# A change to a kernel

A Trainium2 kernel in Tile for eight cores. Each change is traced through the code before it is run; then its result is given, and at the end why.

## The inputs

From the reference program:

~~~python
kernel_name = 'mk_flamingo_gated_d1_seqx_r4_5069a5'
~~~

The reference program's inputs, by name, type and shape, before any split over the cores:

~~~text
x: bfloat16 [8, 512, 256]
ctx_1024: bfloat16 [8, 512, 256]
g_xattn: bfloat16 [1]
g_ffn: bfloat16 [1]
L0_xattn_Wq: bfloat16 [256, 256]
L0_xattn_Wkv: bfloat16 [32, 256]
L0_xattn_Wc: bfloat16 [256, 256]
L0_ffn_gate_w: bfloat16 [256, 8]
L0_ffn_w1: bfloat16 [8, 256, 1024]
L0_ffn_b1: bfloat16 [8, 1024]
L0_ffn_w2: bfloat16 [8, 1024, 256]
L0_ffn_b2: bfloat16 [8, 256]
~~~

## The kernel

This version passes the check below. Parts that the changes do not touch are left out, as marked.

~~~python
import contextlib
import concourse.bass as bass
import concourse.tile as tile
from concourse import mybir
from concourse.libnrt import PhysicalAddress
from concourse.replica_groups import get_dma_mask_from_physical, logical_to_physical_core_id
F32 = mybir.dt.float32
BF = mybir.dt.bfloat16
U32 = mybir.dt.uint32
AF = mybir.ActivationFunctionType
OP = mybir.AluOpType
AX = mybir.AxisListType
CAP = 96
EPS = 1e-5
BANKS = {"L": 3, "S": 2, "O": 2, "V": 1}
def input_shard_spec():
    b = ("core_a", "core_b", "hbm")
    return {"x": (b, None, None), "ctx_1024": (b, None, None)}
def kernel(tc, ins, outs):
    nc = tc.nc
    out = outs[0]
    V, A, G, T, S = nc.vector, nc.scalar, nc.gpsimd, nc.tensor, nc.sync
# ... lines 23 to 31 left out
    ):
        def sb(shape, dt, name, pool=act, **k):
            return pool.tile(shape, dt, name=name, **k)
        def pt(tag, shape, dt=F32, name=None):
            return ps.tile(shape, dt, name=name or ("p" + tag), tag=tag, bufs=BANKS[tag])
# ... lines 37 to 42 left out
        b1r = sb([64, 128], BF, "b1r")
        b2 = sb([8, 256], BF, "b2")
        gg = sb([128, 2], BF, "gg")
        tg = sb([128, 2], F32, "tg")
        tmp1 = sb([128, 1], F32, "tmp1")
        V.memset(tmp1[:], 0.0)
        cin = ins["ctx_1024"][0].rearrange("(p t) d -> p t d", t=4)
        S.dma_start(out=wq[:], in_=ins["L0_xattn_Wq"].rearrange("(k p) d -> p k d", p=128))
        A.dma_start(out=c_sb[:, 0:2, :], in_=cin[:, 0:2, :])
        S.dma_start(out=c_sb[:, 2:4, :], in_=cin[:, 2:4, :])
        A.dma_start(out=x_sb[:], in_=ins["x"][0].rearrange("(p t) d -> p t d", t=4))
        A.activation(tmp1[:], tmp1[:], AF.Exp)
        S.dma_start(out=wkv[:], in_=ins["L0_xattn_Wkv"][:, :])
        S.dma_start(out=wc[:], in_=ins["L0_xattn_Wc"].rearrange("(k p) d -> p k d", p=128))
        S.dma_start(out=gg[:, 0:1], in_=ins["g_xattn"][None, :].to_broadcast([128, 1]))
        S.dma_start(out=gg[:, 1:2], in_=ins["g_ffn"][None, :].to_broadcast([128, 1]))
        S.dma_start(out=gw[:], in_=ins["L0_ffn_gate_w"].rearrange("(k p) e -> p k e", p=128))
        S.dma_start(out=b1r[:], in_=ins["L0_ffn_b1"].rearrange("e (f p) -> (e f) p", p=128))
        S.dma_start(out=b2[:], in_=ins["L0_ffn_b2"][:, :])
# ... lines 62 to 70 left out
        ident = sb([128, 128], BF, "ident", cst)
        tri0 = sb([128, 128], BF, "tri0", cst)
        tri = sb([128, 128], BF, "tri", cst)
        onesb = sb([128, 128], BF, "onesb", cst)
# ... lines 75 to 78 left out
        G.affine_select(out=ident[:], in_=onesb[:], compare_op=OP.is_equal, fill=0.0, base=0,
                        pattern=[[-1, 128]], channel_multiplier=1)
        G.affine_select(out=tri0[:], in_=onesb[:], compare_op=OP.is_gt, fill=0.0, base=0,
                        pattern=[[1, 128]], channel_multiplier=-1)
        G.affine_select(out=tri[:], in_=tri0[:], compare_op=OP.not_equal, fill=-256.0, base=0,
                        pattern=[[-1, 128]], channel_multiplier=1)
        iota = sb([128, 256], BF, "iota", cst)
        G.iota(iota[:, 0:192], pattern=[[1, 192]], base=-256, channel_multiplier=0,
               allow_small_or_imprecise_dtypes=True)
        G.iota(iota[:, 192:256], pattern=[[1, 64]], base=-128, channel_multiplier=0,
               allow_small_or_imprecise_dtypes=True)
        iota8 = sb([128, 2, 2, 8], F32, "iota8", cst)
        G.iota(iota8[:], pattern=[[0, 4], [1, 8]], base=0, channel_multiplier=0,
               allow_small_or_imprecise_dtypes=True)
        hm = sb([128, 8], F32, "hm", cst)
        hmt = sb([128, 8], F32, "hmt", cst)
        G.affine_select(out=hmt[:], in_=onesf[:, 0:8], compare_op=OP.is_ge, fill=0.0, base=0,
                        pattern=[[-16, 8]], channel_multiplier=1)
        G.affine_select(out=hm[:], in_=hmt[:], compare_op=OP.is_ge, fill=0.0, base=15,
                        pattern=[[16, 8]], channel_multiplier=-1)
        nhalf = sb([128, 4], F32, "nhalf", cst)
        G.memset(nhalf[:], -0.5)
        v1 = sb([128, 34], BF, "v1")
        G.memset(v1[:], 0.0)
        idcs = []
        for hf in range(2):
            idc = sb([128, 272], BF, f"idc{hf}")
            G.tensor_copy(idc[:, 0:128], ident[:])
            G.tensor_copy(idc[:, 144:272], ident[:])
            idcs.append(idc)
        def rstd_of(mv, n, name):
            rs = sb([128, n], F32, name + "rs")
            ve = sb([128, n], F32, name + "ve")
            V.tensor_scalar(ve[:], mv[:, :, 1], EPS, None, op0=OP.add)
            G.tensor_tensor(rs[:], ve[:], nhalf[:, 0:n], op=OP.pow)
            return rs
        warm_ps = pt("V", [128, 512], name="warm")
        wsrc = sb([128, 512], BF, "wsrc", cst)
        V.memset(wsrc[:], 1.0)
        for i in range(6):
            T.matmul(warm_ps[:], lhsT=onesb[:], rhs=wsrc[:], start=True, stop=True)
        pid = nc.partition_id(engines=[mybir.EngineType.SP, mybir.EngineType.Pool])
        wqcs = [sb([128, 256], BF, f"wqc{k}") for k in range(2)]
        mvqs = [sb([128, 2], F32, f"mvq{k}") for k in range(2)]
        sts = [sb([128, 6], F32, "stq", wrk) for k in range(2)]
        for k in range(2):
            V.bn_stats(sts[k][:], wq[:, k, :])
        for k in range(2):
            V.bn_aggr(mvqs[k][:], sts[k][:])
        for k in range(2):
            V.tensor_scalar(wqcs[k][:], wq[:, k, :], mvqs[k][:, 0:1], None, op0=OP.subtract)
        def transposes(src, tag):
            ps2 = [pt(tag, [128, 512], BF, name="tr") for d in range(2)]
            for d in range(2):
                for t in range(4):
                    T.transpose(ps2[d][:, t * 128:(t + 1) * 128], src[:, t, d * 128:(d + 1) * 128], ident[:])
            return ps2
        cT_ps = transposes(c_sb, "S")
        w_ps = pt("L", [128, 2, 288], BF, name="wkvq")
        for d in range(2):
            T.transpose(w_ps[:, d, 256:288], wkv[:, d * 128:(d + 1) * 128], ident[0:32, 0:32])
        for k in range(2):
            for d in range(2):
                T.transpose(w_ps[:, d, k * 128:(k + 1) * 128], wq[:, k, d * 128:(d + 1) * 128], ident[:])
        xr_ps = transposes(x_sb, "L")
        cTs = [sb([128, 512], BF, f"cT{d}") for d in range(2)]
        A.copy(cTs[0][:], cT_ps[0][:])
        V.tensor_copy(cTs[1][:], cT_ps[1][:])
        wqT = sb([128, 2, 256], BF, "wqT")
        wkvT = sb([128, 2, 144], BF, "wkvT")
        A.copy(wqT[:], w_ps[:, :, 0:256])
        V.tensor_copy(wkvT[:, :, 0:128].rearrange("p k (r i) -> p k r i", r=8),
                      w_ps[:, :, None, 256:272].to_broadcast([128, 2, 8, 16]))
        V.tensor_copy(wkvT[:, :, 128:144], w_ps[:, :, 272:288])
        gks = [sb([128, 512], BF, f"gk{m}") for m in range(2)]
        xrs = [sb([128, 512], BF, f"xr{m}") for m in range(2)]
        g_ps = [pt("O", [128, 512]) for m in range(2)]
        mvs = [sb([128, 2, 2], F32, f"mv1_{hf}") for hf in range(2)]
        def stats1(t):
            st = sb([128, 6], F32, "st1", wrk)
            V.bn_stats(st[:], x_sb[:, t, :])
            V.bn_aggr(mvs[t // 2][:, t % 2, :], st[:])
        for m in range(2):
            for k in range(2):
                T.matmul(g_ps[m][:], lhsT=wqcs[k][:, m * 128:(m + 1) * 128], rhs=cTs[k][:], start=(k == 0), stop=(k == 1))
        A.copy(xrs[0][:], xr_ps[0][:])
        V.tensor_copy(xrs[1][:], xr_ps[1][:])
        A.copy(gks[0][:], g_ps[0][:])
        stats1(0)
        V.tensor_copy(gks[1][:], g_ps[1][:])
        rss = {}
        def rstd1(hf):
            rss[hf] = rstd_of(mvs[hf], 2, f"a{hf}")
        nmxs = [sb([128, 1], F32, f"nmx{t}") for t in range(4)]
        ssums = [sb([128, 3], F32, "ssum0"), sb([128, 1], F32, "ssum1")]
        sgns = [sb([128, 512], BF, f"sgn{t}") for t in range(4)]
        tiess = [sb([128, 3], F32, "ties0"), sb([128, 1], F32, "ties1")]
        rws = [sb([128, 3], BF, "rw0"), sb([128, 1], BF, "rw1")]
        scs = [pt("L", [128, 512], name="sc") for t in range(3)] + [pt("V", [128, 512], name="sc")]
        def score(t, k):
            T.matmul(scs[t][:], lhsT=xrs[k][:, t * 128:(t + 1) * 128], rhs=gks[k][:], start=(k == 0), stop=(k == 1))
        def sign(t):
            V.tensor_reduce(nmxs[t][:], scs[t][:], axis=AX.X, op=OP.max, negate=True)
            A.activation(sgns[t][:], scs[t][:], AF.Sign, bias=nmxs[t][:], accum_out=ssums[t // 3][:, t % 3:t % 3 + 1])
        def tie(c):
            V.tensor_scalar(tiess[c][:], ssums[c][:], 512.0, None, op0=OP.add)
            with nc.allow_low_precision("0/1 row weights"):
                V.reciprocal(rws[c][:], tiess[c][:])
        kp = sb([128, 4, 128], BF, "kp")
        vp = sb([128, 4, 16], F32, "vp")
        kv_pss = []
        def kvproj(jj):
            kv_ps = pt("S", [128, 2, 256])
            for j in range(2):
                jb = jj * 2 + j
                for k in range(2):
                    T.matmul(kv_ps[:, j, 0:144], lhsT=cTs[k][:, jb * 128:(jb + 1) * 128], rhs=wkvT[:, k, :],
                             start=(j == 0 and k == 0), stop=(j == 1 and k == 1), skip_group_check=True)
            kv_pss.append(kv_ps)
        xhs = [sb([128, 2, 256], BF, f"xh{hf}") for hf in range(2)]
        def normx(t):
            hf, c = divmod(t, 2)
            V.tensor_scalar(xhs[hf][:, c, :], x_sb[:, t, :], mvs[hf][:, c, 0:1], rss[hf][:, c:c + 1],
                            op0=OP.subtract, op1=OP.mult)
        xTs = [sb([128, 2, 256], BF, f"xT{hf}") for hf in range(2)]
        qTs = [sb([128, 2, 256], BF, f"qT{hf}") for hf in range(2)]
        xTp = {}
        def xtrans(hf):
            xTp[hf] = pt("S", [128, 2, 2, 128], BF)
            for t in range(2):
                for d in range(2):
                    T.transpose(xTp[hf][:, d, t, :], xhs[hf][:, t, d * 128:(d + 1) * 128], ident[:])
        def qproj(hf):
            q_ps = pt("S", [128, 2, 256])
            for m in range(2):
                for k in range(2):
                    T.matmul(q_ps[:, m, :], lhsT=wqT[:, k, m * 128:(m + 1) * 128], rhs=xTs[hf][:, k, :],
                             start=(m == 0 and k == 0), stop=(m == 1 and k == 1), skip_group_check=True)
            A.copy(qTs[hf][:], q_ps[:])
        wcT = sb([128, 2, 256], BF, "wcT")
        b1T = sb([128, 64], F32, "b1T")
        gwc = sb([128, 2, 8], BF, "gwc")
        htg = sb([128, 2], F32, "htg")
        score(0, 0)
        score(1, 0)
        kvproj(0)
        score(0, 1)
        score(1, 1)
        kvproj(1)
        score(2, 0)
        score(2, 1)
        score(3, 0)
        score(3, 1)
        stats1(1)
        rstd1(0)
        for jj in range(2):
            A.copy(kp[:, jj * 2:jj * 2 + 2, :], kv_pss[jj][:, :, 0:128])
            if jj == 0:
                sign(0)
        A.copy(vp[:, 0:2, :], kv_pss[0][:, :, 128:144])
        sign(1)
        A.copy(vp[:, 2:4, :], kv_pss[1][:, :, 128:144])
        sign(2)
        sign(3)
        normx(0)
        normx(1)
        tie(0)
        xtrans(0)
        V.tensor_copy(xTs[0][:], xTp[0][:].rearrange("p d t c -> p d (t c)"))
        tie(1)
        cn_ps = pt("L", [128, 4])
        def counts(t):
            rw = rws[t // 3][:, t % 3:t % 3 + 1]
            T.matmul(cn_ps[:], lhsT=onesb[:], rhs=rw.to_broadcast([128, 4]), start=(t == 0), stop=False,
                     skip_group_check=True)
            for j in range(4):
                T.matmul(cn_ps[:, j:j + 1], lhsT=sgns[t][:, j * 128:(j + 1) * 128], rhs=rw,
                         start=False, stop=(j == 3 and t == 3), skip_group_check=True)
        for t in range(3):
            counts(t)
        wcT_ps = pt("O", [128, 2, 256], BF)
        for k in range(2):
            for d in range(2):
                T.transpose(wcT_ps[:, d, k * 128:(k + 1) * 128], wc[:, k, d * 128:(d + 1) * 128], ident[:])
        counts(3)
        cnt = sb([128, 4], F32, "cnt")
        mskf = sb([128, 4], F32, "mskf")
        mskb = sb([128, 4], BF, "mskb")
        V.tensor_scalar(mskb[:], cn_ps[:], 1e-3, None, op0=OP.is_gt)
        A.activation(tg[:], gg[:], AF.Tanh)
        rk_ps = pt("L", [128, 4])
        T.matmul(rk_ps[:], lhsT=tri[:], rhs=mskb[:], start=True, stop=False, skip_group_check=True)
        for j in range(1, 4):
            T.matmul(rk_ps[:, j:4], lhsT=onesb[:], rhs=mskb[:, 0:4 - j], start=False, stop=(j == 3), skip_group_check=True)
        rk = sb([128, 4], F32, "rk")
        V.tensor_copy(rk[:], rk_ps[:])
        qproj(0)
        A.copy(cnt[:], cn_ps[:])
        G.tensor_copy(mskf[:], mskb[:])
        A.activation(wcT[:], wcT_ps[:], AF.Copy, scale=tg[:, 0:1])
        b1_ps = pt("O", [128, 64], BF)
        T.transpose(b1_ps[:], b1r[:], ident[0:64, 0:64])
        A.copy(b1T[:], b1_ps[:])
        Ps = [sb([128, 256], BF, f"P{j}") for j in range(4)]
        for j in range(4):
            V.tensor_scalar(Ps[j][:], iota[:], rk[:, j:j + 1], None, op0=OP.is_equal)
        kT_ps = pt("L", [128, 192])
        for j in range(4):
            T.matmul(kT_ps[:], lhsT=kp[:, j, :], rhs=Ps[j][:, 0:192], start=(j == 0), stop=(j == 3))
        kTb = sb([128, 320], BF, "kTb")
        ksts = [sb([128, 384], BF, f"kst{r}") for r in range(4)]
        def kmask(r):
            a, b = 2 * r, 2 * r + 1
            V.tensor_scalar(ksts[r][:, 0:192], kTb[:, 0:192], hm[:, a:a + 1], None, op0=OP.mult)
            V.tensor_scalar(ksts[r][:, 192:384], kTb[:, 128:320], hm[:, b:b + 1], None, op0=OP.mult)
        V.tensor_scalar(ksts[0][:, 0:192], kT_ps[:], hm[:, 0:1], None, op0=OP.mult)
        A.activation(ksts[0][:, 192:256], kT_ps[:, 128:192], AF.Copy, scale=hm[:, 1:2])
        A.activation(ksts[0][:, 256:384], kT_ps[:, 0:128], AF.Copy, scale=hm[:, 1:2])
        V.tensor_copy(kTb[:, 0:192], kT_ps[:])
        V.tensor_copy(kTb[:, 192:320], kTb[:, 0:128])
        for r in range(1, 4):
            kmask(r)
        vx = sb([128, 4, 17], BF, "vx")
        V.tensor_tensor(vx[:, :, 0:16], vp[:], cnt[:, :, None].to_broadcast([128, 4, 16]), op=OP.mult)
        V.tensor_copy(vx[:, :, 16], cnt[:])
        v0 = sb([128, 17], BF, "v0")
        def values():
            v_ps = pt("S", [128, 2, 17])
            for s in range(2):
                for j in range(4):
                    T.matmul(v_ps[:, s, :], lhsT=Ps[j][:, s * 128:(s + 1) * 128], rhs=vx[:, j, :],
                             start=(s == 0 and j == 0), stop=(s == 1 and j == 3), skip_group_check=True)
            V.tensor_copy(v0[:], v_ps[:, 0, :])
            V.tensor_copy(v1[0:64, 0:17], v_ps[0:64, 1, :])
            V.tensor_copy(v1[64:128, 17:34], v_ps[64:128, 1, :])
        def gates():
            gm_ps = pt("S", [128, 8])
            for k in range(2):
                T.matmul(gm_ps[:], lhsT=mean[:], rhs=gw[:, k, :], start=(k == 0), stop=(k == 1))
            V.tensor_tensor(gwc[:], gw[:], gm_ps[:, None, :].to_broadcast([128, 2, 8]), op=OP.subtract)
            V.tensor_scalar(htg[:, 0:1], tg[:, 1:2], 0.5, None, op0=OP.mult)
            V.tensor_scalar(htg[:, 1:2], tg[:, 1:2], -0.5, None, op0=OP.mult)
        o_bfs = [sb([128, 2, 2, 128], BF, f"o_bf{hf}") for hf in range(2)]
        oTs = [sb([128, 2, 2, 128], BF, f"oT{hf}") for hf in range(2)]
        opvs = {}
        exs = {}
        def qk(hf, m, g, i):
            q = qTs[hf][:, m, :]
            if i == 0:
                exs[hf, m, g] = sb([128, 6, 256], BF, "ex", wrk)
# ... lines 329 to 338 left out
            A.activation(ex[:, 2 * i:2 * i + 2, :], lg[:], AF.Exp, scale=0.25)
        def pv(hf, m, g):
            ex = exs[hf, m, g]
            if g == 0:
                opvs[hf, m] = pt("VO"[m], [128, 2, 8, 17], name="opv")
            opv = opvs[hf, m]
            for i in range(2):
                r = 2 * g + i
                for t in range(2):
                    tt = slice(t * 128, (t + 1) * 128)
                    dst = opv[:, t, 2 * r:2 * r + 2, :]
                    T.matmul(dst, lhsT=ex[:, 2 * i, tt], rhs=v1[:], start=(r == 0 and t == 0), stop=False,
                             skip_group_check=True)
                    T.matmul(dst[:, 0, :], lhsT=ex[:, 2 * i + 1, tt], rhs=v0[:], start=False, stop=False,
                             skip_group_check=True)
                    T.matmul(dst[:, 1, :], lhsT=ex[:, 4 + i, tt], rhs=v0[:], start=False, stop=(r == 3 and t == 1),
                             skip_group_check=True)
        def norm(hf, m):
            opv = opvs[hf, m]
            rec = sb([128, 2, 8], F32, "rec", wrk)
            V.reciprocal(rec[:], opv[:, :, :, 16])
            V.tensor_tensor(o_bfs[hf][:, m].rearrange("p t (h i) -> p t h i", h=8),
                            opv[:, :, :, 0:16], rec[:, :, :, None].to_broadcast([128, 2, 8, 16]), op=OP.mult)
        def otrans(hf, m):
            oT_ps = pt("S", [128, 2, 128], BF)
            for t in range(2):
                T.transpose(oT_ps[:, t, :], o_bfs[hf][:, m, t, :], ident[:])
            V.tensor_copy(oTs[hf][:, m], oT_ps[:])
        res = {}
        accs = {}
        def outproj(hf, d):
            if d == 0:
                accs[hf] = pt("O" if hf < 2 else "V", [128, 2, 256], name=f"acc{hf}")
                for t in range(2):
                    T.matmul(accs[hf][:, t, :], lhsT=ident[:], rhs=x_sb[:, hf % 2 * 2 + t, :], start=(t == 0), stop=False,
                             skip_group_check=True)
            for t in range(2):
                T.matmul(accs[hf][:, t, :], lhsT=oTs[hf][:, d, t, :], rhs=wcT[:, d, :], start=False, stop=False,
                         skip_group_check=True)
        R = {}
        def r_copy(hf):
            R[hf] = r = {}
            r["xw"] = xw = sb([128, 2, 256], BF, f"xw{hf}")
            V.tensor_copy(xw[:], accs[hf][:])
            r["mv"] = sb([128, 2, 2], F32, f"mv{hf}")
        def r_stats(hf, t):
            st = sb([128, 6], F32, "st2", wrk)
            V.bn_stats(st[:], accs[hf][:, t, :])
            V.bn_aggr(R[hf]["mv"][:, t, :], st[:])
        def r_trans(hf):
            r = R[hf]
            r["x2T_ps"] = x2T_ps = pt("S", [128, 2, 2, 128], BF)
            for t in range(2):
                for d in range(2):
                    T.transpose(x2T_ps[:, d, t, :], r["xw"][:, t, d * 128:(d + 1) * 128], ident[:])
        def r_evac(hf):
            r = R[hf]
            r["x2T"] = x2T = sb([128, 2, 2, 128], BF, f"x2T{hf}")
            V.tensor_copy(x2T[:], r["x2T_ps"][:])
        def r_rstd(hf):
            r = R[hf]
            r["rs"] = rstd_of(r["mv"], 2, f"b{hf}")
        def r_gate(hf):
            r = R[hf]
            gl_ps = pt("S", [128, 2, 8])
            for t in range(2):
                for d in range(2):
                    T.matmul(gl_ps[:, t, :], lhsT=r["x2T"][:, d, t, :], rhs=gwc[:, d, :], start=(t == 0 and d == 0),
                             stop=(t == 1 and d == 1), skip_group_check=True)
            gl = sb([128, 2, 8], F32, f"gl{hf}")
            V.tensor_copy(gl[:], gl_ps[:])
            mxs = [sb([128, 8], F32, f"mx{hf}{t}") for t in range(2)]
            ix = sb([128, 2, 8], U32, f"ix{hf}")
            for t in range(2):
                V.max(mxs[t][:], gl[:, t, :])
            for t in range(2):
                V.max_index(ix[:, t, :], mxs[t][:], gl[:, t, :])
            r["eq"] = eq = sb([128, 2, 2, 8], BF, f"eq{hf}")
            V.tensor_tensor(eq[:], iota8[:], ix[:, :, 0:2, None].to_broadcast([128, 2, 2, 8]), op=OP.is_equal)
            r["Mb"] = Mb = sb([128, 2, 8], BF, f"Mb{hf}")
            V.tensor_tensor(Mb[:], eq[:, :, 0], eq[:, :, 1], op=OP.add)
            df = sb([128, 2], F32, f"df{hf}")
            for t in range(2):
                V.tensor_scalar(df[:, t:t + 1], mxs[t][:, 0:1], mxs[t][:, 1:2], r["rs"][:, t:t + 1],
                                op0=OP.subtract, op1=OP.mult)
            r["df"] = df
        def r_x2(hf):
            r = R[hf]
            r["x2"] = x2 = sb([128, 2, 256], BF, f"x2{hf}")
            for t in range(2):
                V.tensor_scalar(x2[:, t, :], r["xw"][:, t, :], r["mv"][:, t, 0:1], r["rs"][:, t:t + 1],
                                op0=OP.subtract, op1=OP.mult)
        def r_pos(hf):
            r = R[hf]
            pos_ps = pt("S", [128, 2, 8])
            T.matmul(pos_ps[:], lhsT=tri[:], rhs=r["Mb"][:], start=True, stop=False, skip_group_check=True)
            T.matmul(pos_ps[:, 1, :], lhsT=onesb[:], rhs=r["Mb"][:, 0, :], start=False, stop=True, skip_group_check=True)
            pos = sb([128, 2, 8], F32, f"pos{hf}")
            V.tensor_copy(pos[:], pos_ps[:])
            res[hf] = (accs[hf], r["x2"], pos)
        def r_tanh(hf):
            r = R[hf]
            r["th"] = th = sb([128, 2], F32, f"th{hf}")
            A.activation(th[:], r["df"][:], AF.Tanh, scale=0.5)
        def r_weights(hf):
            r = R[hf]
            wt = sb([128, 2, 2], F32, f"wt{hf}")
            V.tensor_scalar(wt[:, :, 0], r["th"][:], htg[:, 0:1], htg[:, 0:1], op0=OP.mult, op1=OP.add)
            V.tensor_scalar(wt[:, :, 1], r["th"][:], htg[:, 1:2], htg[:, 0:1], op0=OP.mult, op1=OP.add)
            cw = sb([128, 2, 2, 8], F32, f"cw{hf}")
            V.tensor_tensor(cw[:], r["eq"][:], wt[:, :, :, None].to_broadcast([128, 2, 2, 8]), op=OP.mult)
            cb = idcs[hf][:, 128:144].rearrange("p (t e) -> p t e", t=2)
            V.tensor_tensor(cb, cw[:, :, 0], cw[:, :, 1], op=OP.add)
        def r_bias1(hf):
            cT2_ps = pt("S", [8, 2, 128], BF)
            for t in range(2):
                T.transpose(cT2_ps[:, t, :], idcs[hf][:, 128 + 8 * t:136 + 8 * t], ident[:])
            R[hf]["cT2"] = cT2 = sb([8, 2, 128], BF, f"cT2{hf}")
            V.tensor_copy(cT2[:], cT2_ps[:])
        def r_bias2(hf):
            for t in range(2):
                T.matmul(accs[hf][:, t, :], lhsT=R[hf]["cT2"][:, t, :], rhs=b2[:], start=False, stop=False,
                         skip_group_check=True)
        xes, hs, pws, ys, wss = {}, {}, {}, {}, {}
        Pes = {}
        def onehot(i):
            hf, e = divmod(i, 8)
            pos = res[hf][2]
            Pes[i] = sb([128, 2, CAP], BF, "Pe", wrk)
            for t in range(2):
                V.tensor_scalar(Pes[i][:, t, :], iota[:, 0:CAP], pos[:, t, e:e + 1], None, op0=OP.is_equal)
        def dispatch(i):
            hf, e = divmod(i, 8)
            x2 = res[hf][1]
            xe_ps = pt("S", [128, 2, CAP])
            for d in range(2):
                for t in range(2):
                    T.matmul(xe_ps[:, d, :], lhsT=x2[:, t, d * 128:(d + 1) * 128], rhs=Pes[i][:, t, :],
                             start=(d == 0 and t == 0), stop=(d == 1 and t == 1), skip_group_check=True)
            xe = sb([128, 2, CAP], BF, "xe", wrk)
            V.tensor_copy(xe[:], xe_ps[:])
            xes[i] = xe
        def up(i, g):
            e = i % 8
            if g == 0:
                hs[i] = sb([128, 8, CAP], BF, "h", wrk)
            h = hs[i]
            h_ps = pt("L", [128, 4, CAP])
            for f4 in range(4):
                f = g * 4 + f4
                for k in range(2):
                    T.matmul(h_ps[:, f4, :], lhsT=w1s[e][:, k, f * 128:(f + 1) * 128], rhs=xes[i][:, k, :],
                             start=(f4 == 0 and k == 0), stop=(f4 == 3 and k == 1), skip_group_check=True)
            for f4 in range(4):
                f = g * 4 + f4
                A.activation(h[:, f, :], h_ps[:, f4, :], AF.Gelu, bias=b1T[:, e * 8 + f:e * 8 + f + 1])
        def slots(i):
            hf, e = divmod(i, 8)
            idc = idcs[hf]
            pT_ps = pt("S", [CAP, 264])
            T.matmul(pT_ps[:, 0:136], lhsT=Pes[i][:, 0, :], rhs=idc[:, 0:136], start=True, stop=False, skip_group_check=True)
            T.matmul(pT_ps[:, 128:264], lhsT=Pes[i][:, 1, :], rhs=idc[:, 136:272], start=False, stop=True, skip_group_check=True)
            pw = sb([CAP, 264], BF, "pw", wrk)
            ws = sb([CAP, 1], F32, "ws", wrk)
            V.tensor_copy(pw[:], pT_ps[:])
            V.tensor_copy(ws[:], pT_ps[:, 128 + e:129 + e])
            pws[i], wss[i] = pw, ws
        def down(i):
            e = i % 8
            y_ps = pt("V", [CAP, 256])
            for f in range(8):
                T.matmul(y_ps[:], lhsT=hs[i][:, f, :], rhs=w2s[e][:, f, :], start=(f == 0), stop=(f == 7))
            y = sb([CAP, 256], BF, "y", wrk)
            V.tensor_scalar(y[:], y_ps[:], wss[i][:, 0:1], None, op0=OP.mult)
            ys[i] = y
        def combine(i):
            hf, e = divmod(i, 8)
            acc = res[hf][0]
            for t in range(2):
                T.matmul(acc[:, t, :], lhsT=pws[i][:, t * 136:t * 136 + 128], rhs=ys[i][:], start=False,
                         stop=(e == 7 and t == 1), skip_group_check=True)
        everys = [sb([128, 8, 256], BF, f"every{t}") for t in range(4)]
        out4 = out.rearrange("b (p t) d -> p b t d", t=4)
        def finish_half(hf, source):
            mines = [sb([128, 256], BF, "mine", min4) for t in range(2)]
            for t in range(2):
                V.tensor_copy(mines[t][:], source[:, t, :])
            for arm in tc.SwitchCoreId([mybir.EngineType.Pool]):
                rank = arm.logical % 8
                base = arm.logical - rank
                root = logical_to_physical_core_id(base, arm.node_id_4)
                pa = PhysicalAddress.from_phys(root, node_id=arm.node_id_4)
                masks = [get_dma_mask_from_physical(logical_to_physical_core_id(base + r, arm.node_id_4), root)
                         for r in range(8)]
                total = sum(bin(m).count("1") for m in masks)
                for t in range(2):
                    cc.remote_dma(everys[2 * hf + t][:, rank], mines[t][:], remote_sem=cc.sems[2 * hf + t], pid=pa.pnc,
                                  routing_id=pa.rid, dma_engine_mask=masks[rank])
            with tc.If(pid == 0):
                for t in (2 * hf, 2 * hf + 1):
                    cc.wait_inc(cc.sems[t], total, acquire=[everys[t][:]])
                    S.dma_start(out=out4[:, :, t, :], in_=everys[t][:])
        totals = []
        bd = sb([128, 128], BF, "bd", cst)
        thr = sb([128, 11], F32, "thr", cst)
        vios = sb([128, 2, 11], BF, "vios")
        bad = sb([1, 1], mybir.dt.int32, "bad")
        kmax = sb([128, 1], F32, "kmax")
        qms = [sb([128, 2], F32, f"qm{hf}") for hf in range(2)]
        bprs = [sb([128, 2], BF, f"bpr{hf}") for hf in range(2)]
        def check_consts():
            G.tensor_copy(bd[:].rearrange("p (h i) -> p h i", h=8), hm[:, :, None].to_broadcast([128, 8, 16]))
            G.memset(thr[:, 0:2], 240.0)
            G.memset(thr[:, 2:10], CAP + 0.5)
            G.memset(thr[:, 10:11], 192.5)
        def check_bound(hf):
            if hf == 0:
                V.tensor_reduce(kmax[:], kTb[:, 0:192], axis=AX.X, op=OP.max, apply_absolute_value=True)
            V.tensor_reduce(qms[hf][:], qTs[hf][:], axis=AX.X, op=OP.max, apply_absolute_value=True)
            V.tensor_scalar(bprs[hf][:], qms[hf][:], kmax[:, 0:1], None, op0=OP.mult)
        def check_half(hf):
            c_ps = pt("S", [128, 11])
            T.matmul(c_ps[:, 0:2], lhsT=bd[:], rhs=bprs[hf][:], start=True, stop=False, skip_group_check=True)
            for t in range(2):
                T.matmul(c_ps[:, 2:10], lhsT=onesb[:], rhs=R[hf]["Mb"][:, t, :], start=False, stop=False, skip_group_check=True)
            for j in range(4):
                T.matmul(c_ps[:, 10:11], lhsT=onesb[:], rhs=mskb[:, j:j + 1], start=False, stop=(j == 3), skip_group_check=True)
            V.tensor_tensor(vios[:, hf, :], c_ps[:], thr[:], op=OP.is_gt)
        def check_all():
            v_ps = pt("S", [1, 22])
            T.matmul(v_ps[:], lhsT=onesb[:, 0:1], rhs=vios[:], start=True, stop=True)
            badf = sb([1, 1], F32, "badf")
            V.tensor_reduce(badf[:], v_ps[:], axis=AX.X, op=OP.max)
            V.tensor_scalar(bad[:], badf[:], 1.0, None, op0=OP.min)
        def long_way():
            kT_ps = pt("L", [128, 512])
            for k in range(2):
                T.matmul(kT_ps[:], lhsT=wkvT[:, k, 0:128], rhs=cTs[k][:], start=(k == 0), stop=(k == 1))
            k8 = sb([128, 512], BF, "k8")
            V.tensor_copy(k8[:], kT_ps[:])
            nm_ps = pt("L", [128, 512])
            for j in range(4):
                mb = sb([128, 128], BF, "mb", lng)
                V.tensor_scalar(mb[:], onesb[:], mskf[:, j:j + 1], None, op0=OP.mult)
                T.matmul(nm_ps[:, j * 128:(j + 1) * 128], lhsT=mb[:], rhs=ident[:], start=(j == 0), stop=(j == 3),
                         skip_group_check=True)
            negm = sb([128, 512], F32, "negm")
            V.tensor_scalar(negm[:], nm_ps[:], 1.0, 1e30, op0=OP.subtract, op1=OP.mult)
            for hf in range(2):
                o_bfs.append(sb([128, 2, 2, 128], BF, f"o_long{hf}"))
                oTs.append(sb([128, 2, 2, 128], BF, f"oT_long{hf}"))
                idcs.append(sb([128, 272], BF, f"idc_long{hf}"))
            for h in range(8):
                kh = sb([128, 512], BF, "kh", lng)
                V.tensor_scalar(kh[:], k8[:], hm[:, h:h + 1], None, op0=OP.mult)
                for hf in range(2):
                    for m in range(2):
                        for t in range(2):
                            lg = pt("L", [128, 512])
                            T.matmul(lg[:], lhsT=qTs[hf][:, m, t * 128:(t + 1) * 128], rhs=kh[:], start=True, stop=True)
                            lm = sb([128, 512], F32, "lm", lng)
                            V.tensor_tensor(lm[:], lg[:], negm[:], op=OP.add)
                            nmx = sb([128, 1], F32, "lnmx", lng)
                            V.tensor_reduce(nmx[:], lm[:], axis=AX.X, op=OP.max, negate=True)
                            nm4 = sb([128, 1], F32, "lnm4", lng)
                            V.tensor_scalar(nm4[:], nmx[:], 0.25, None, op0=OP.mult)
                            p = sb([128, 512], BF, "lp", lng)
                            A.activation(p[:], lm[:], AF.Exp, scale=0.25, bias=nm4[:])
                            pT_ps = pt("S", [128, 4, 128], BF)
                            for j in range(4):
                                T.transpose(pT_ps[:, j, :], p[:, j * 128:(j + 1) * 128], ident[:])
                            pT = sb([128, 4, 128], BF, "lpT", lng)
                            V.tensor_copy(pT[:], pT_ps[:])
# ... lines 612 to 614 left out
                            rec = sb([128, 1], F32, "lrec", lng)
                            V.reciprocal(rec[:], po[:, 16:17])
                            V.tensor_scalar(o_bfs[2 + hf][:, m, t, h * 16:(h + 1) * 16], po[:, 0:16], rec[:, 0:1], None,
                                            op0=OP.mult)
            for hf in (2, 3):
                for m in range(2):
# ... lines 621 to 623 left out
                r_copy(hf)
                for t in range(2):
                    r_stats(hf, t)
                r_trans(hf)
                r_evac(hf)
                r_rstd(hf)
                r_gate(hf)
                r_x2(hf)
                r_tanh(hf)
                r_weights(hf)
                r_bias1(hf)
                r_bias2(hf)
                x2, x2T = R[hf]["x2"], sb([128, 2, 2, 128], BF, f"x2n{hf}")
                x2T_ps = pt("S", [128, 2, 2, 128], BF)
                for t in range(2):
                    for d in range(2):
                        T.transpose(x2T_ps[:, d, t, :], x2[:, t, d * 128:(d + 1) * 128], ident[:])
                V.tensor_copy(x2T[:], x2T_ps[:])
                cf = sb([128, 2, 8], F32, f"cf{hf}")
                V.tensor_copy(cf[:], idcs[hf][:, 128:144].rearrange("p (t e) -> p t e", t=2))
                total = sb([128, 2, 256], F32, f"tot{hf}")
                V.tensor_copy(total[:], accs[hf][:])
                for e in range(8):
                    h = sb([128, 8, 256], BF, "lh", lng)
                    for f in range(8):
                        h_ps = pt("L", [128, 256])
                        for k in range(2):
                            T.matmul(h_ps[:], lhsT=w1s[e][:, k, f * 128:(f + 1) * 128], rhs=x2T[:, k],
                                     start=(k == 0), stop=(k == 1))
                        A.activation(h[:, f, :], h_ps[:], AF.Gelu, bias=b1T[:, e * 8 + f:e * 8 + f + 1])
                    for t in range(2):
                        y_ps = pt("L", [128, 256])
# ... lines 656 to 658 left out
                        V.scalar_tensor_tensor(total[:, t, :], y_ps[:], cf[:, t, e:e + 1], total[:, t, :],
                                               op0=OP.mult, op1=OP.add)
                totals.append(total)
        lgs = iter([(hf, m, g, i) for hf in range(2) for m in range(2) for g in range(2) for i in range(3)])
        def nx(n=1):
            for _ in range(n):
                qk(*next(lgs))
        stack = contextlib.ExitStack()
        cc = stack.enter_context(tc.collective(replica_groups=[list(range(8))], shared_outs=[ev[:] for ev in everys], sems=4))
        nx(3)
        values()
        nx(2)
        stats1(2)
        stats1(3)
        rstd1(1)
        pv(0, 0, 0)
        nx(3)
        pv(0, 0, 1)
        normx(2)
        normx(3)
        norm(0, 0)
        nx(2)
        xtrans(1)
        V.tensor_copy(xTs[1][:], xTp[1][:].rearrange("p d t c -> p d (t c)"))
        nx(1)
        pv(0, 1, 0)
        otrans(0, 0)
        nx(1)
        qproj(1)
        outproj(0, 0)
        gates()
        check_consts()
        check_bound(0)
        nx(2)
        pv(0, 1, 1)
        norm(0, 1)
        nx(3)
        otrans(0, 1)
        nx(1)
        pv(1, 0, 0)
        outproj(0, 1)
        r_copy(0)
        nx(3)
        pv(1, 0, 1)
        r_trans(0)
        r_stats(0, 0)
        r_stats(0, 1)
        r_evac(0)
        r_rstd(0)
        nx(2)
        r_gate(0)
        nx(1)
        pv(1, 1, 0)
        r_x2(0)
        r_pos(0)
        onehot(0)
        r_tanh(0)
        A.activation(tmp1[:], tmp1[:], AF.Gelu)
        dispatch(0)
        onehot(1)
        norm(1, 0)
        pv(1, 1, 1)
        up(0, 0)
        dispatch(1)
        up(0, 1)
        norm(1, 1)
        r_weights(0)
        otrans(1, 0)
        otrans(1, 1)
        onehot(2)
        slots(0)
        up(1, 0)
        r_bias1(0)
        outproj(1, 0)
        outproj(1, 1)
        r_copy(1)
        up(1, 1)
        r_bias2(0)
        dispatch(2)
        slots(1)
        r_stats(1, 0)
        down(0)
        onehot(3)
        r_trans(1)
        check_bound(1)
        check_half(0)
        rest = {2: (lambda: r_stats(1, 1), lambda: (r_rstd(1), r_evac(1))),
                3: (lambda: r_gate(1), lambda: r_x2(1)),
                4: (lambda: (r_tanh(1), check_half(1)), lambda: (r_pos(1), check_all())),
                5: (lambda: r_weights(1), lambda: onehot(8)),
                6: (lambda: r_bias1(1), lambda: onehot(9)),
                7: (lambda: r_bias2(1), lambda: None)}
        def items(a, b):
            for i in range(a, b):
                if i < 16:
                    up(i, 0)
                combine(i - 2)
                if i - 2 == 7:
                    finish_half(0, accs[0])
                if i < 16:
                    up(i, 1)
                if i in rest:
                    rest[i][0]()
                if i < 15:
                    dispatch(i + 1)
                if i < 16:
                    slots(i)
                if i <= 16:
                    down(i - 1)
                if i in rest:
                    rest[i][1]()
                if i < 14 and (i + 2) % 8 not in (0, 1):
                    onehot(i + 2)
        items(2, 8)
# ... lines 773 to 784 left out
~~~

## The check

Each version is built for the chip and then run in the instruction-level simulator with its race detector on. The run must end, and the outputs must be finite and agree with the reference within bounds. A version can fail by a data race, a semaphore race, a deadlock, NaN or inf, wrong values, a read of memory that it has not written, or a refusal by the build. The simulator fills memory that was never written with NaN and refuses most reads of bytes that still belong to an earlier tile. Tile gives a tile its slot at its first write; tiles of one tag take their slots in the order in which the code first writes them, while other ready work may be reordered; a deadlock over slots is found when the kernel is built. The race detector takes semaphore waits and drains, with what follows from them, as order. Queue order serves between TensorE's matmuls and transposes, except in the row-tile case below; on another engine it does not order a compute instruction's write after an earlier compute instruction's read, whatever the distance. It also counts as data races, when nothing orders them, two engines on one PSUM bank and 32-partition quadrant, reads included; two matmuls from different row tiles of one tiling mode into one bank and quadrant; and two Pool instructions in which different Q7 cores both read or both write the same 16 partitions, the cores being counted from each operand's start partition. A wait on an engine's compute instruction covers its earlier compute instructions. Most reads of SBUF or PSUM bytes last written under another tensor's name are refused, padding included.

## Change 1, to the kernel above

~~~diff
--- before.py
+++ after.py
@@ -112,11 +112,11 @@
             V.tensor_scalar(ve[:], mv[:, :, 1], EPS, None, op0=OP.add)
             G.tensor_tensor(rs[:], ve[:], nhalf[:, 0:n], op=OP.pow)
             return rs
-        warm_ps = pt("V", [128, 512], name="warm")
-        wsrc = sb([128, 512], BF, "wsrc", cst)
-        V.memset(wsrc[:], 1.0)
-        for i in range(6):
-            T.matmul(warm_ps[:], lhsT=onesb[:], rhs=wsrc[:], start=True, stop=True)
+        def warm(tag, n):
+            ps1 = pt(tag, [128, 512], name="warm")
+            for i in range(n):
+                T.matmul(ps1[:], lhsT=onesb[:], rhs=onesb[:, None, :].to_broadcast([128, 4, 128]), start=True, stop=True)
+        warm("V", 6)
         pid = nc.partition_id(engines=[mybir.EngineType.SP, mybir.EngineType.Pool])
         wqcs = [sb([128, 256], BF, f"wqc{k}") for k in range(2)]
         mvqs = [sb([128, 2], F32, f"mvq{k}") for k in range(2)]
@@ -142,14 +142,8 @@
                 T.transpose(w_ps[:, d, k * 128:(k + 1) * 128], wq[:, k, d * 128:(d + 1) * 128], ident[:])
         xr_ps = transposes(x_sb, "L")
         cTs = [sb([128, 512], BF, f"cT{d}") for d in range(2)]
-        A.copy(cTs[0][:], cT_ps[0][:])
-        V.tensor_copy(cTs[1][:], cT_ps[1][:])
         wqT = sb([128, 2, 256], BF, "wqT")
         wkvT = sb([128, 2, 144], BF, "wkvT")
-        A.copy(wqT[:], w_ps[:, :, 0:256])
-        V.tensor_copy(wkvT[:, :, 0:128].rearrange("p k (r i) -> p k r i", r=8),
-                      w_ps[:, :, None, 256:272].to_broadcast([128, 2, 8, 16]))
-        V.tensor_copy(wkvT[:, :, 128:144], w_ps[:, :, 272:288])
         gks = [sb([128, 512], BF, f"gk{m}") for m in range(2)]
         xrs = [sb([128, 512], BF, f"xr{m}") for m in range(2)]
         g_ps = [pt("O", [128, 512]) for m in range(2)]
@@ -161,14 +155,22 @@
         for m in range(2):
             for k in range(2):
                 T.matmul(g_ps[m][:], lhsT=wqcs[k][:, m * 128:(m + 1) * 128], rhs=cTs[k][:], start=(k == 0), stop=(k == 1))
+        A.copy(cTs[0][:], cT_ps[0][:])
+        V.tensor_copy(cTs[1][:], cT_ps[1][:])
         A.copy(xrs[0][:], xr_ps[0][:])
+        stats1(0)
         V.tensor_copy(xrs[1][:], xr_ps[1][:])
+        stats1(1)
         A.copy(gks[0][:], g_ps[0][:])
-        stats1(0)
         V.tensor_copy(gks[1][:], g_ps[1][:])
+        A.copy(wkvT[:, :, 0:128].rearrange("p k (r i) -> p k r i", r=8),
+               w_ps[:, :, None, 256:272].to_broadcast([128, 2, 8, 16]))
+        A.copy(wkvT[:, :, 128:144], w_ps[:, :, 272:288])
+        A.copy(wqT[:], w_ps[:, :, 0:256])
         rss = {}
         def rstd1(hf):
             rss[hf] = rstd_of(mvs[hf], 2, f"a{hf}")
+        rstd1(0)
         nmxs = [sb([128, 1], F32, f"nmx{t}") for t in range(4)]
         ssums = [sb([128, 3], F32, "ssum0"), sb([128, 1], F32, "ssum1")]
         sgns = [sb([128, 512], BF, f"sgn{t}") for t in range(4)]
@@ -178,12 +180,16 @@
         def score(t, k):
             T.matmul(scs[t][:], lhsT=xrs[k][:, t * 128:(t + 1) * 128], rhs=gks[k][:], start=(k == 0), stop=(k == 1))
         def sign(t):
-            V.tensor_reduce(nmxs[t][:], scs[t][:], axis=AX.X, op=OP.max, negate=True)
+            V.tensor_reduce(nmxs[t][:], scs[t][:], axis=AX.X, op=OP.max, negate=(t < 3))
+            if t == 3:
+                V.tensor_scalar(sgns[t][:], scs[t][:], nmxs[t][:], 0.0, op0=OP.is_equal, op1=OP.add, accum_out=ssums[1][:])
+                return
             A.activation(sgns[t][:], scs[t][:], AF.Sign, bias=nmxs[t][:], accum_out=ssums[t // 3][:, t % 3:t % 3 + 1])
         def tie(c):
-            V.tensor_scalar(tiess[c][:], ssums[c][:], 512.0, None, op0=OP.add)
+            if c == 0:
+                V.tensor_scalar(tiess[c][:], ssums[c][:], 512.0, None, op0=OP.add)
             with nc.allow_low_precision("0/1 row weights"):
-                V.reciprocal(rws[c][:], tiess[c][:])
+                V.reciprocal(rws[c][:], (tiess if c == 0 else ssums)[c][:])
         kp = sb([128, 4, 128], BF, "kp")
         vp = sb([128, 4, 16], F32, "vp")
         kv_pss = []
@@ -214,58 +220,56 @@
                 for k in range(2):
                     T.matmul(q_ps[:, m, :], lhsT=wqT[:, k, m * 128:(m + 1) * 128], rhs=xTs[hf][:, k, :],
                              start=(m == 0 and k == 0), stop=(m == 1 and k == 1), skip_group_check=True)
-            A.copy(qTs[hf][:], q_ps[:])
+            if hf == 0:
+                A.copy(qTs[hf][:], q_ps[:])
+            else:
+                V.tensor_copy(qTs[hf][:], q_ps[:])
         wcT = sb([128, 2, 256], BF, "wcT")
         b1T = sb([128, 64], F32, "b1T")
         gwc = sb([128, 2, 8], BF, "gwc")
         htg = sb([128, 2], F32, "htg")
-        score(0, 0)
-        score(1, 0)
-        kvproj(0)
-        score(0, 1)
-        score(1, 1)
-        kvproj(1)
-        score(2, 0)
-        score(2, 1)
-        score(3, 0)
-        score(3, 1)
-        stats1(1)
-        rstd1(0)
+        for t in range(4):
+            for k in range(2):
+                score(t, k)
+            if t == 1:
+                kvproj(0)
+                kvproj(1)
         for jj in range(2):
             A.copy(kp[:, jj * 2:jj * 2 + 2, :], kv_pss[jj][:, :, 0:128])
-            if jj == 0:
-                sign(0)
-        A.copy(vp[:, 0:2, :], kv_pss[0][:, :, 128:144])
-        sign(1)
-        A.copy(vp[:, 2:4, :], kv_pss[1][:, :, 128:144])
-        sign(2)
-        sign(3)
-        normx(0)
-        normx(1)
-        tie(0)
-        xtrans(0)
-        V.tensor_copy(xTs[0][:], xTp[0][:].rearrange("p d t c -> p d (t c)"))
-        tie(1)
-        cn_ps = pt("L", [128, 4])
-        def counts(t):
-            rw = rws[t // 3][:, t % 3:t % 3 + 1]
-            T.matmul(cn_ps[:], lhsT=onesb[:], rhs=rw.to_broadcast([128, 4]), start=(t == 0), stop=False,
-                     skip_group_check=True)
-            for j in range(4):
-                T.matmul(cn_ps[:, j:j + 1], lhsT=sgns[t][:, j * 128:(j + 1) * 128], rhs=rw,
-                         start=False, stop=(j == 3 and t == 3), skip_group_check=True)
-        for t in range(3):
-            counts(t)
+            A.copy(vp[:, jj * 2:jj * 2 + 2, :], kv_pss[jj][:, :, 128:144])
         wcT_ps = pt("O", [128, 2, 256], BF)
         for k in range(2):
             for d in range(2):
                 T.transpose(wcT_ps[:, d, k * 128:(k + 1) * 128], wc[:, k, d * 128:(d + 1) * 128], ident[:])
-        counts(3)
+        b1_ps = pt("O", [128, 64], BF)
+        T.transpose(b1_ps[:], b1r[:], ident[0:64, 0:64])
+        warm("S", 7)
+        for t in range(4):
+            sign(t)
+        A.activation(tg[:], gg[:], AF.Tanh)
+        A.activation(wcT[:], wcT_ps[:], AF.Copy, scale=tg[:, 0:1])
+        A.copy(b1T[:], b1_ps[:])
+        tie(1)
+        tie(0)
+        normx(0)
+        normx(1)
+        cn_ps = pt("L", [128, 4])
+        def counts(t):
+            rw = rws[t // 3][:, t % 3:t % 3 + 1]
+            if t < 3:
+                T.matmul(cn_ps[:], lhsT=onesb[:], rhs=rw.to_broadcast([128, 4]), start=(t == 0), stop=False,
+                         skip_group_check=True)
+            for j in range(4):
+                T.matmul(cn_ps[:, j:j + 1], lhsT=sgns[t][:, j * 128:(j + 1) * 128], rhs=rw,
+                         start=False, stop=(j == 3 and t == 3), skip_group_check=True)
+        for t in range(4):
+            counts(t)
+        xtrans(0)
         cnt = sb([128, 4], F32, "cnt")
         mskf = sb([128, 4], F32, "mskf")
         mskb = sb([128, 4], BF, "mskb")
         V.tensor_scalar(mskb[:], cn_ps[:], 1e-3, None, op0=OP.is_gt)
-        A.activation(tg[:], gg[:], AF.Tanh)
+        V.tensor_copy(xTs[0][:], xTp[0][:].rearrange("p d t c -> p d (t c)"))
         rk_ps = pt("L", [128, 4])
         T.matmul(rk_ps[:], lhsT=tri[:], rhs=mskb[:], start=True, stop=False, skip_group_check=True)
         for j in range(1, 4):
@@ -273,12 +277,9 @@
         rk = sb([128, 4], F32, "rk")
         V.tensor_copy(rk[:], rk_ps[:])
         qproj(0)
+        warm("V", 1)
         A.copy(cnt[:], cn_ps[:])
         G.tensor_copy(mskf[:], mskb[:])
-        A.activation(wcT[:], wcT_ps[:], AF.Copy, scale=tg[:, 0:1])
-        b1_ps = pt("O", [128, 64], BF)
-        T.transpose(b1_ps[:], b1r[:], ident[0:64, 0:64])
-        A.copy(b1T[:], b1_ps[:])
         Ps = [sb([128, 256], BF, f"P{j}") for j in range(4)]
         for j in range(4):
             V.tensor_scalar(Ps[j][:], iota[:], rk[:, j:j + 1], None, op0=OP.is_equal)
@@ -291,13 +292,14 @@
             a, b = 2 * r, 2 * r + 1
             V.tensor_scalar(ksts[r][:, 0:192], kTb[:, 0:192], hm[:, a:a + 1], None, op0=OP.mult)
             V.tensor_scalar(ksts[r][:, 192:384], kTb[:, 128:320], hm[:, b:b + 1], None, op0=OP.mult)
-        V.tensor_scalar(ksts[0][:, 0:192], kT_ps[:], hm[:, 0:1], None, op0=OP.mult)
-        A.activation(ksts[0][:, 192:256], kT_ps[:, 128:192], AF.Copy, scale=hm[:, 1:2])
-        A.activation(ksts[0][:, 256:384], kT_ps[:, 0:128], AF.Copy, scale=hm[:, 1:2])
         V.tensor_copy(kTb[:, 0:192], kT_ps[:])
+        A.activation(ksts[0][:, 192:256], kTb[:, 128:192], AF.Copy, scale=hm[:, 1:2])
+        V.tensor_scalar(ksts[0][:, 0:192], kTb[:, 0:192], hm[:, 0:1], None, op0=OP.mult)
         V.tensor_copy(kTb[:, 192:320], kTb[:, 0:128])
-        for r in range(1, 4):
-            kmask(r)
+        kmask(1)
+        V.tensor_scalar(ksts[0][:, 256:384], kTb[:, 0:128], hm[:, 1:2], None, op0=OP.mult)
+        kmask(2)
+        kmask(3)
         vx = sb([128, 4, 17], BF, "vx")
         V.tensor_tensor(vx[:, :, 0:16], vp[:], cnt[:, :, None].to_broadcast([128, 4, 16]), op=OP.mult)
         V.tensor_copy(vx[:, :, 16], cnt[:])
@@ -400,6 +402,29 @@
             r["rs"] = rstd_of(r["mv"], 2, f"b{hf}")
         def r_gate(hf):
             r = R[hf]
+            r["gl"] = gl_ps = pt("S", [128, 2, 8])
+            for t in range(2):
+                for d in range(2):
+                    T.matmul(gl_ps[:, t, :], lhsT=r["x2T"][:, d, t, :], rhs=gwc[:, d, :], start=(t == 0 and d == 0),
+                             stop=(t == 1 and d == 1), skip_group_check=True)
+            mx = sb([128, 2, 8], F32, f"mx{hf}")
+            for t in range(2):
+                V.max(mx[:, t, :], gl_ps[:, t, :])
+            r["Mb"] = Mb = sb([128, 2, 8], BF, f"Mb{hf}")
+            V.tensor_tensor(Mb[:], gl_ps[:], mx[:, :, 1:2].to_broadcast([128, 2, 8]), op=OP.is_ge)
+            r["eq"] = eq = sb([128, 2, 2, 8], BF, f"eq{hf}")
+            V.tensor_tensor(eq[:, :, 0], gl_ps[:], mx[:, :, 0:1].to_broadcast([128, 2, 8]), op=OP.is_ge)
+            r["mx"] = mx
+        def r_df(hf):
+            r = R[hf]
+            mx, eq = r["mx"], r["eq"]
+            df0 = sb([128, 2], F32, f"df0{hf}")
+            r["df"] = df = sb([128, 2], F32, f"df{hf}")
+            V.tensor_tensor(df0[:], mx[:, :, 0], mx[:, :, 1], op=OP.subtract)
+            V.tensor_tensor(eq[:, :, 1], r["Mb"][:], eq[:, :, 0], op=OP.subtract)
+            V.tensor_tensor(df[:], df0[:], r["rs"][:], op=OP.mult)
+        def r_gate_exact(hf):
+            r = R[hf]
             gl_ps = pt("S", [128, 2, 8])
             for t in range(2):
                 for d in range(2):
@@ -540,8 +565,8 @@
                     S.dma_start(out=out4[:, :, t, :], in_=everys[t][:])
         totals = []
         bd = sb([128, 128], BF, "bd", cst)
-        thr = sb([128, 11], F32, "thr", cst)
-        vios = sb([128, 2, 11], BF, "vios")
+        thr = sb([128, 12], F32, "thr", cst)
+        vios = sb([128, 2, 12], BF, "vios")
         bad = sb([1, 1], mybir.dt.int32, "bad")
         kmax = sb([128, 1], F32, "kmax")
         qms = [sb([128, 2], F32, f"qm{hf}") for hf in range(2)]
@@ -551,21 +576,26 @@
             G.memset(thr[:, 0:2], 240.0)
             G.memset(thr[:, 2:10], CAP + 0.5)
             G.memset(thr[:, 10:11], 192.5)
+            G.memset(thr[:, 11:12], 512.5)
         def check_bound(hf):
             if hf == 0:
                 V.tensor_reduce(kmax[:], kTb[:, 0:192], axis=AX.X, op=OP.max, apply_absolute_value=True)
             V.tensor_reduce(qms[hf][:], qTs[hf][:], axis=AX.X, op=OP.max, apply_absolute_value=True)
             V.tensor_scalar(bprs[hf][:], qms[hf][:], kmax[:, 0:1], None, op0=OP.mult)
         def check_half(hf):
-            c_ps = pt("S", [128, 11])
+            c_ps = pt("S", [128, 12])
             T.matmul(c_ps[:, 0:2], lhsT=bd[:], rhs=bprs[hf][:], start=True, stop=False, skip_group_check=True)
             for t in range(2):
                 T.matmul(c_ps[:, 2:10], lhsT=onesb[:], rhs=R[hf]["Mb"][:, t, :], start=False, stop=False, skip_group_check=True)
             for j in range(4):
-                T.matmul(c_ps[:, 10:11], lhsT=onesb[:], rhs=mskb[:, j:j + 1], start=False, stop=(j == 3), skip_group_check=True)
+                T.matmul(c_ps[:, 10:11], lhsT=onesb[:], rhs=mskb[:, j:j + 1], start=False, stop=False, skip_group_check=True)
+            for t in range(2):
+                for e in range(8):
+                    T.matmul(c_ps[:, 11:12], lhsT=onesb[:], rhs=R[hf]["Mb"][:, t, e:e + 1], start=False,
+                             stop=(t == 1 and e == 7), skip_group_check=True)
             V.tensor_tensor(vios[:, hf, :], c_ps[:], thr[:], op=OP.is_gt)
         def check_all():
-            v_ps = pt("S", [1, 22])
+            v_ps = pt("S", [1, 24])
             T.matmul(v_ps[:], lhsT=onesb[:, 0:1], rhs=vios[:], start=True, stop=True)
             badf = sb([1, 1], F32, "badf")
             V.tensor_reduce(badf[:], v_ps[:], axis=AX.X, op=OP.max)
@@ -627,7 +657,7 @@
                 r_trans(hf)
                 r_evac(hf)
                 r_rstd(hf)
-                r_gate(hf)
+                r_gate_exact(hf)
                 r_x2(hf)
                 r_tanh(hf)
                 r_weights(hf)
@@ -672,28 +702,29 @@
         stats1(3)
         rstd1(1)
         pv(0, 0, 0)
-        nx(3)
-        pv(0, 0, 1)
+        nx(2)
         normx(2)
         normx(3)
+        nx(1)
+        xtrans(1)
+        V.tensor_copy(xTs[1][:], xTp[1][:].rearrange("p d t c -> p d (t c)"))
+        pv(0, 0, 1)
+        nx(1)
+        qproj(1)
         norm(0, 0)
         nx(2)
-        xtrans(1)
-        V.tensor_copy(xTs[1][:], xTp[1][:].rearrange("p d t c -> p d (t c)"))
-        nx(1)
         pv(0, 1, 0)
         otrans(0, 0)
         nx(1)
-        qproj(1)
         outproj(0, 0)
         gates()
         check_consts()
-        check_bound(0)
         nx(2)
         pv(0, 1, 1)
         norm(0, 1)
         nx(3)
         otrans(0, 1)
+        check_bound(0)
         nx(1)
         pv(1, 0, 0)
         outproj(0, 1)
@@ -709,15 +740,17 @@
         r_gate(0)
         nx(1)
         pv(1, 1, 0)
+        A.activation(tmp1[:], tmp1[:], AF.Gelu)
+        r_df(0)
         r_x2(0)
         r_pos(0)
         onehot(0)
         r_tanh(0)
-        A.activation(tmp1[:], tmp1[:], AF.Gelu)
+        pv(1, 1, 1)
+        warm("L", 2)
         dispatch(0)
         onehot(1)
         norm(1, 0)
-        pv(1, 1, 1)
         up(0, 0)
         dispatch(1)
         up(0, 1)
@@ -743,7 +776,7 @@
         check_bound(1)
         check_half(0)
         rest = {2: (lambda: r_stats(1, 1), lambda: (r_rstd(1), r_evac(1))),
-                3: (lambda: r_gate(1), lambda: r_x2(1)),
+                3: (lambda: r_gate(1), lambda: (r_df(1), r_x2(1))),
                 4: (lambda: (r_tanh(1), check_half(1)), lambda: (r_pos(1), check_all())),
                 5: (lambda: r_weights(1), lambda: onehot(8)),
                 6: (lambda: r_bias1(1), lambda: onehot(9)),
@@ -752,11 +785,11 @@
             for i in range(a, b):
                 if i < 16:
                     up(i, 0)
+                if i < 16:
+                    up(i, 1)
                 combine(i - 2)
                 if i - 2 == 7:
                     finish_half(0, accs[0])
-                if i < 16:
-                    up(i, 1)
                 if i in rest:
                     rest[i][0]()
                 if i < 15:
~~~

### Trace

1. Hunk by hunk.
- Hunk 1: the `warm_ps`/`wsrc` block becomes `warm(tag, n)`, with a broadcast view of `onesb` as moving operand and a PSUM tile of the given tag.
- Hunks 2 and 3: the evacuations of `cT_ps` into `cTs` and of `w_ps` into `wqT`/`wkvT` move below the `g_ps` matmuls. The `wkvT` copies go to ScalarE. `stats1(1)` and `rstd1(0)` move earlier.
- Hunk 4: `sign(3)` uses a VectorE equality mask with `accum_out`, and `tie(1)` reads `ssums[1]`.
- Hunk 5: scores, kv copies, `wcT_ps`, `b1_ps`, `counts` and `xtrans(0)` are reordered. `warm("S", 7)` is added, and qproj(1) is evacuated by VectorE.
- Hunk 6: `warm("V", 1)` is added, and the `wcT`/`b1T` work is gone from its old place.
- Hunk 7: the `ksts[0]` writes read `kTb` instead of `kT_ps`.
- Hunk 8: a new `r_gate` works from PSUM, `r_df` is added, and the old gate becomes `r_gate_exact`.
- Hunks 9 and 10: `thr`, `vios`, `c_ps` and `v_ps` widen from 11 to 12 (and 22 to 24).
- Hunk 11: `long_way` calls `r_gate_exact`.
- Remaining hunks: order in the main sequence, `warm("L", 2)`, `r_df` in `rest`, and `up(i, 1)` before `combine`.

2. Hunk 1. `onesb[:, None, :].to_broadcast([128, 4, 128])` gives 4*128 = 512 moving columns, the limit for one matmul, and 512 fp32 outputs fill one 2 KiB bank. Both operands are bf16 in SBUF. `onesb` was already `lhsT` of the old warm matmuls, and `affine_select` reads it above, so its writer (in left-out lines) precedes. `start=True, stop=True` overwrites on every trip. Nothing reads the result, so the slot goes free after the last matmul.

3. Hunks 2 and 3, the moved copies. Who writes `cTs` before its first read? The code order after the change, with the context lines placed:
- `cT_ps = transposes(c_sb, "S")` writes the PSUM tiles.
- `cTs = [sb([128, 512], BF, f"cT{d}") for d in range(2)]` only names two tiles.
- `wqT`, `wkvT`, `gks`, `xrs`, `g_ps`, `mvs` and `stats1` are declared.
- `T.matmul(g_ps[m][:], lhsT=wqcs[k][:, m * 128:(m + 1) * 128], rhs=cTs[k][:], start=(k == 0), stop=(k == 1))` runs for (m, k) = (0,0), (0,1), (1,0), (1,1).
- Only then come `A.copy(cTs[0][:], cT_ps[0][:])` and `V.tensor_copy(cTs[1][:], cT_ps[1][:])`.

At (0,0) the matmul reads `cTs[0]`, all 128 partitions by 512 columns, and no printed instruction has written it. At (0,1) it reads `cTs[1]`, also unwritten. Could the lines between hunks 2 and 3 hold a write? The kernel prints them: `mvs` and `def stats1(t)` only. Could the scheduler turn the order round? Dependencies follow the access history in program order. The copy recorded after the matmul is a write after a read, so it must wait for the matmul; it cannot feed it. Each name `cT0`, `cT1` is its own tile, so no earlier contents under that name exist.

4. What the faulty read meets. A tile gets its slot at its first write, and for `cTs` that write follows all four reads. The matmul therefore reads a tile that holds nothing of its own: never-written bytes, NaN-filled, or bytes of whatever lay there. Would the form be a slot deadlock instead? That would need the copy to wait for the matmul while the matmul waits for the copy's slot. The printed lines show no rule that a reader waits for a later writer. The Trainium skill does not say how a tool reports it. An unwritten-memory finding fits most directly.

5. The other operands of that place. `wqcs[k]` is written by `V.tensor_scalar(wqcs[k][:], ...)` above. `xrs` and `gks` are written before `score`. `wkvT` and `wqT` are written before `kvproj` and `qproj`. The new `A.copy` from `w_ps[:, :, None, 256:272]` broadcasts to [128, 2, 8, 16], and ScalarE may read bf16 PSUM. Only `cTs` is out of order.

6. Slots of tags in hunks 3 to 6. L (3 slots): `w_ps`, `xr` twice, then `sc` 0 to 2. Their evacuations all stand before the first `score`. S (2 slots): `cT_ps` twice, then `kv_ps` twice, `warm`, `xTp`. `cT_ps` is freed by the moved copies, and the kv tiles by four A copies written before `warm("S", 7)`. V (1 slot): `warm`, `sc` 3, `warm("V", 1)`, `opv`. `sc` 3 is last read in `sign(3)`. O (2 slots): `g_ps` twice, `wcT_ps`, `b1_ps`, then `opv` with m = 1. `wcT` and `b1T` are evacuated well before. No cycle appears.

7. `sign(3)`. `negate=(t < 3)` leaves the plain maximum for t = 3. `is_equal` gives a 0/1 mask, and `op1=OP.add` with `accum_out` sums it to the tie count. Then `rws[1]` = 1/count. In `counts(3)` the mask needs no added ones, so the `if t < 3` skip is right: for t < 3, sign + 1 is the mask and `ssums` + 512 the count. The group still starts at t = 0 and ends at j = 3, t = 3.

8. Hunk 7. `kTb[:, 0:192]` is written before the reads of columns 0:192. Columns 192:320 are written before `kmask(1)` reads 128:320. `ksts[0][:, 192:384]` is still covered: 192:256 by A, 256:384 by V.

9. Hunks 8 to 11. `Mb` and `eq` compare `gl_ps` (PSUM) with `mx` (SBUF), so only one PSUM tensor input per VectorE instruction. `eq[:, :, 1]` is filled in `r_df`, which precedes `r_weights`. `r_df` needs `r["rs"]`, set by `r_rstd` earlier for both halves. `c_ps` column 11 sums to 128*2*2 = 512 without ties, against 512.5; its bits are clear after the `start=True` matmul on columns 0:2. 2*12 = 24 matches `v_ps`. The rest of `long_way` is partly left out.

10. The order changes. `up(i, 0)` and `up(i, 1)` take two of three L slots. `warm("L", 2)` takes one and releases it. `combine(i - 2)` still reads `pws` and `ys` from earlier trips. Nothing here fails earlier than step 3.

11. Weighing. The `g_ps` matmuls reading `cTs` ahead of their only writers is certain on every schedule and is met near the start. Expected form: a read of unwritten tile memory, with a build-time slot complaint or NaN downstream as less likely forms. The forecast is failure by a read of memory never written.

Verdict before the run: it reads memory that it has not written, or goes out of bounds (chance of passing: 3 in 100).

### Result

The version read memory that it had not written, or went out of bounds.

~~~text
concourse.bass_interp.WorkerFailure: Worker process crashed during simulation: 1 (exit code 1), 2 (exit code 1), 3 (exit code 1), 4 (exit code 1), 5 (exit code 1), 6 (exit code 1), 7 (exit code 1), 8 (exit code 1)
Worker 1 raised RuntimeError: Attempt to read data for sbuf tensor cT0_256 (id: 53) accessed memory that's uninitialized
(The other workers' errors are in this exception's `raised`, and on stderr.)
~~~

## Trying a fix

Step 3 found this: `cT0_256` is `cTs[0]`, read on (0, 0) by the `g_ps` matmul before `A.copy(cTs[0][:], cT_ps[0][:])`, its only writer. All eight workers crashed; worker 1 names the tensor. `cTs[1]` has the same fault, so both copies must precede the loop.

~~~diff
--- before.py
+++ after.py
@@ -153,9 +153,9 @@
             V.bn_stats(st[:], x_sb[:, t, :])
             V.bn_aggr(mvs[t // 2][:, t % 2, :], st[:])
+        A.copy(cTs[0][:], cT_ps[0][:])
+        V.tensor_copy(cTs[1][:], cT_ps[1][:])
         for m in range(2):
             for k in range(2):
                 T.matmul(g_ps[m][:], lhsT=wqcs[k][:, m * 128:(m + 1) * 128], rhs=cTs[k][:], start=(k == 0), stop=(k == 1))
-        A.copy(cTs[0][:], cT_ps[0][:])
-        V.tensor_copy(cTs[1][:], cT_ps[1][:])
         A.copy(xrs[0][:], xr_ps[0][:])
         stats1(0)
~~~

Both copies now come first in program order, so the four matmuls wait for written `cTs` tiles. No tile is added, and the two S slots of `cT_ps` are still freed before `kvproj`. The remaining risk is a later fault that the early crash hid, in the equality mask of `sign(3)`, the PSUM gate or the widened checks. The other printed reads follow their writers, so a pass is likely. Chance of passing: 86 in 100.

The patched version passed the check.

The pass confirms that the early reads of `cTs` were the fault, that the build accepts the rest of the change, and that the detector accepts what of it ran; the patched version was not run on a chip. The patch cures the fault and gives up only the placing of two copies below the loop. The `w_ps` copies stay late, ahead of their readers. The mask of `sign(3)`, the PSUM gate and the widened checks passed together, and none was tested alone.

## Why change 1 failed

The deciding rule is that program order defines the producer: Tile orders a read only behind writes already recorded, and holds a later write behind the read. It comes from Tile's tracking of accesses. Before the change both copies stood above the loop, which gave its matmuls a producer to wait for.

A chip would be harmed too. With no write ahead of them, the `g_ps` matmuls would multiply whatever SBUF bytes lay there, and `gks`, the scores and the tie counts all derive from `g_ps`. The chip itself was not run.

The trace in hindsight. The forecast was right, by the right cause. Step 3 decided it. The result settles step 4's doubt over the form: an uninitialized read in the simulator, not a slot deadlock at build.

Step 6 is loose in "Their evacuations all stand before the first `score`": that holds for `w_ps` and the two `xr` tiles, while `sc` 0 to 2 in the same list are written by `score` itself. Its finding of no cycle agrees with the patched version, which passed the build and the check.

Step 2's writer of `onesb` and step 9's `long_way` rest partly on left-out lines.

To carry over. When a change moves the writes of tiles, such as PSUM evacuations, past other instructions, check for each tile that those instructions read that its writer still stands earlier in the code, because Tile orders a read only behind writes already recorded.
